# A change to a kernel

A Trainium2 kernel in raw Bass. Each change is traced through the code before it is run; then its result is given, and at the end why.

## The inputs

From the reference program:

~~~python
kernel_name = 'mk_gps_d2_gnn_r16_f355c3'
~~~

The reference program's inputs, by name, type and shape:

~~~text
x: float32 [625, 768]
src: int32 [10000]
dst: int32 [10000]
edge_type_3: int32 [10000]
node_type_3: int32 [625]
L0_gnn_node_emb: float32 [3, 128]
L0_gnn_w_rel1: float32 [3, 896, 896]
L0_gnn_w_root1: float32 [896, 896]
L0_gnn_b1: float32 [896]
L0_gnn_w_rel2: float32 [3, 896, 768]
L0_gnn_w_root2: float32 [896, 768]
L0_gnn_b2: float32 [768]
L0_gnn_w_rel3: float32 [3, 768, 768]
L0_gnn_w_root3: float32 [768, 768]
L0_gnn_b3: float32 [768]
L0_mix_W_qkv: float32 [768, 2304]
L0_mix_b_qkv: float32 [2304]
L0_mix_W_proj: float32 [768, 768]
L0_mix_b_proj: float32 [768]
L0_mix_random_features: float32 [256, 64]
L0_ffn_w_fc: float32 [192, 768]
L0_ffn_b_fc: float32 [192]
L0_ffn_w_proj: float32 [768, 192]
L0_ffn_b_proj: float32 [768]
L0_ffn_alpha_e: float32 [3]
L0_ffn_alpha_r: float32 [3]
L1_gnn_W: float32 [768, 768]
L1_gnn_b: float32 [768]
L1_mix_W_qkv: float32 [768, 2304]
L1_mix_W_proj: float32 [768, 768]
L1_mix_b_proj: float32 [768]
L1_mix_gamma: float32 [768]
L1_mix_beta: float32 [768]
L1_mix_random_features: float32 [256, 64]
L1_ffn_Wg_s: float32 [1, 768, 1536]
L1_ffn_Wu_s: float32 [1, 768, 1536]
L1_ffn_Wd_s: float32 [1, 1536, 768]
L1_ffn_Wg_r: float32 [8, 768, 1536]
L1_ffn_Wu_r: float32 [8, 768, 1536]
L1_ffn_Wd_r: float32 [8, 1536, 768]
L1_ffn_W_router: float32 [768, 8]
L1_ffn_expert_bias: float32 [8]
~~~

## The kernel

This version passes the check below. Parts that the changes do not touch are left out, as marked.

~~~python
from contextlib import ExitStack
import numpy as np
import concourse.bass as bass
from concourse import mybir
F32 = mybir.dt.float32
F32R = mybir.dt.float32r
BF16 = mybir.dt.bfloat16
F16 = mybir.dt.float16
I32 = mybir.dt.int32
U32 = mybir.dt.uint32
ALU = mybir.AluOpType
ACT = mybir.ActivationFunctionType
AX = mybir.AxisListType
P = 128
NODES = 625
TT = (NODES + P - 1) // P
TS = [min(P, NODES - P * t) for t in range(TT)]
ROWS = [(t, 0, P) for t in range(TT - 1)] + [(TT - 1, 0, 112), (TT - 1, 112, TS[TT - 1])]
HN = 314
NT = 2 * HN
D = 768
# ... lines 22 to 25 left out
EDGES = 10000
EP = 125
ET = EDGES // EP
# ... lines 29 to 40 left out
RING_SLOTS = 2
def weight_view(w):
    return w.rearrange("(k p) n -> p k n", p=P)
class Ring:
    def __init__(self, k):
        self.raw = k.sb("ring_raw", [P, RING_SLOTS, WE_GNN], F32)
# ... lines 47 to 50 left out
        self.lo_done = k.lasting_sem("ring_lo_done")
# ... lines 52 to 56 left out
        self.ring, self.chunks, self.base = ring, chunks, len(ring.parts)
# ... lines 58 to 63 left out
        kt, cols, _ = self.chunks[n]
        slot = (self.base + n) % RING_SLOTS
        return [b[:, slot, 0:kt * cols].rearrange("p (k c) -> p k c", c=cols) for b in (self.ring.hi, self.ring.lo)]
def load_chunk(sp, st, n):
    g, ring = st.base + n, st.ring
    kt, cols, parts = st.chunks[n]
    if g >= RING_SLOTS:
        sp.wait_ge(ring.lo_done, g - RING_SLOTS + 1)
    dst = ring.raw[:, g % RING_SLOTS, 0:kt * cols].rearrange("p (k c) -> p k c", c=cols)
    for c0, c1, src in parts:
        sp.dma_start(dst[:, :, c0:c1], src).then_inc(ring.loaded[g % RING_SLOTS], 16)
# ... lines 75 to 77 left out
def stream_loads(sp, st, first=RING_SLOTS):
# ... lines 79 to 82 left out
def ring_high(act, st, n):
    if n == len(st.chunks):
        act.wait_ge(*st.freed[n - RING_SLOTS])
        return ring_high(act, st.next, 0)
    if n >= RING_SLOTS:
        act.wait_ge(*st.freed[n - RING_SLOTS])
    g, ring = st.base + n, st.ring
    size = st.chunks[n][0] * st.chunks[n][1]
    act.wait_ge(ring.loaded[g % RING_SLOTS], ring.landed(g))
    act.activation(ring.hi[:, g % RING_SLOTS, 0:size], ring.raw[:, g % RING_SLOTS, 0:size], ACT.Copy).then_inc(ring.hi_done, 1)
def ring_low(dve, st, n):
    if n == len(st.chunks):
        return ring_low(dve, st.next, 0)
    g, ring = st.base + n, st.ring
    size = st.chunks[n][0] * st.chunks[n][1]
    raw, hi, lo = [b[:, g % RING_SLOTS, 0:size] for b in (ring.raw, ring.hi, ring.lo)]
    dve.wait_ge(ring.hi_done, g + 1)
    dve.tensor_tensor(lo, raw, hi.bitcast(F32), ALU.subtract).then_inc(ring.lo_done, 1)
# ... lines 101 to 105 left out
def attend_chunks(w_qkv):
    pw = weight_view(w_qkv)
    chunks = {}
    for c, n in enumerate(V_CHUNK):
        chunks[n] = (KD, 256, [(0, 256, pw[:, :, 2 * D + c * 256:2 * D + (c + 1) * 256])])
    for p, n in enumerate(PAIR_CHUNK):
        chunks[n] = (KD, 256, [(0, P, pw[:, :, p * P:(p + 1) * P]), (P, 2 * P, pw[:, :, D + p * P:D + (p + 1) * P])])
    return [chunks[n] for n in range(len(chunks))]
# ... lines 114 to 117 left out
def rgcn_chunks(w_rel, w_root):
    d_in, d_out = w_root.shape
    sides, chunks = (w_rel[0], w_rel[1], w_rel[2], w_root), []
    for c, w in column_cuts(d_out):
        for group in (sides[0:2], sides[2:4]) if w == P else [(m,) for m in sides]:
            chunks.append((d_in // P, w * len(group),
                           [(w * i, w * (i + 1), weight_view(m)[:, :, c:c + w]) for i, m in enumerate(group)]))
    return chunks
def split_product(pe, out, lhs, rhs, first, last):
    for i, (a, b) in enumerate(((0, 0), (0, 1), (1, 0))):
        mm = pe.matmul(out, lhs[a], rhs[b], start=(first and i == 0), stop=(last and i == 2))
    return mm
def split_product_wide(pe, bank_pair, lhs, rhs, first, last):
    for i, (a, b) in enumerate(((0, 0), (0, 1), (1, 0))):
# ... lines 132 to 150 left out
        ts = TS[t]
# ... lines 152 to 169 left out
def lead_values(k):
    return k.a[:].rearrange("p t d -> p (t d)")[:, 1024:1024 + TT * 256].rearrange("p (t n) -> p t n", n=256)
def phase_attend(k, name, second, rf=None):
    FUNC = ACT.Exp if second else ACT.Relu
    KV_SCALE = 1.0 / MF if second else 1.0 / (DH * MF)
    with ExitStack() as ctx:
        k.begin(ctx)
        st = k.streams[name]
# ... lines 178 to 202 left out
        else:
            bv, bq, bp = k.v_bias, k.qk_bias, k.out_bias
# ... lines 205 to 209 left out
        st.freed.update({n: (s["v_mm"], TT * (c + 1)) for c, n in enumerate(V_CHUNK)})
        st.freed.update({n: (s["qk_mm"], 2 * (p + 1)) for p, n in enumerate(PAIR_CHUNK)})
# ... lines 212 to 257 left out
        def _(pe):
            def values(c):
                pe.wait_ge(*st.split(V_CHUNK[c]))
                wh = st.views(V_CHUNK[c])
                for t in range(TT):
# ... lines 263 to 267 left out
                    elif second and i == TT + 1:
                        pe.wait_ge(s["v_lo"], 1)
                    elif i >= TT + 2:
                        pe.wait_ge(s["v_lo"] if second else s["v_f"], i - 1)
                    for j in range(KD):
                        mm = split_product(pe, value_bank(i)[0:TS[t], 0:256],
# ... lines 274 to 276 left out
            def project_unit(p, u):
# ... lines 278 to 281 left out
                if u == 0:
# ... lines 283 to 285 left out
                    elif p >= 2:
# ... lines 287 to 323 left out
            def features_q(p):
                for m in range(4):
                    i = p * 4 + m
                    if m == 0:
# ... lines 328 to 330 left out
                        elif second:
# ... lines 332 to 340 left out
                    hd, e = divmod(m, 2)
# ... lines 342 to 356 left out
                    elif m == 1:
# ... lines 358 to 375 left out
            def keys_values(p):
# ... lines 377 to 379 left out
                elif p >= 1:
# ... lines 381 to 383 left out
                for m in range(4):
                    hd, e = divmod(m, 2)
# ... lines 386 to 391 left out
            def attend(p):
# ... lines 393 to 396 left out
                for n, hd in enumerate((1, 0)):
# ... lines 398 to 437 left out
        def _(act):
            if second:
                act.dma_start(rfin, rf.rearrange("(a p) d -> p a d", p=P)).then_inc(s["rf_in"], 16)
            def v_high(i):
                c, t = divmod(i, TT)
# ... lines 443 to 446 left out
                elif i < TT:
                    act.wait_ge(s["v_mm"], i + 1)
                    src = lead_values(k)[0:TS[t], t, :]
# ... lines 450 to 476 left out
            for i in range(2 * TT):
                v_high(i)
                if i % TT == TT - 1:
                    ring_high(act, st, 2 + i // TT)
# ... lines 481 to 484 left out
            if second:
# ... lines 486 to 489 left out
                ring_high(act, st, 4)
            else:
                ring_high(act, st, 4)
# ... lines 493 to 496 left out
            for p in range(PAIRS):
                for t in range(TT):
# ... lines 499 to 502 left out
                    if second:
                        if t >= 2:
                            act.wait_ge(s["pk_lo"], i - 1)
                        elif p >= 1:
# ... lines 507 to 522 left out
                for m in range(4):
# ... lines 524 to 531 left out
                        else:
                            act.wait_ge(s["pk_lo"], TT * (p + 1))
                        act.activation(halves(pf[:, m % 2, :]), src, FUNC).then_inc(s["pq_f"], 1)
                    act.activation(halves(phiq[:, m, 0, :]), src, FUNC).then_inc(s["pq_hi"], 1)
                    if m == 0 and p + 1 < PAIRS and not second:
# ... lines 537 to 543 stand in the diff
                if second:
                    act.wait_ge(s["kv_mm"], p + 1)
                    if p >= 1:
                        act.wait_ge(s["kv_f"], p)
                    for hd in range(2):
# ... lines 549 to 553 left out
                else:
                    act.wait_ge(s["by_mm"], 2 * p + 1)
                    act.activation(by_value[:, 1, :], k.pair[1][:, 1, 0:MF], ACT.Copy).then_inc(s["by_act"], 1)
                    for n, hd in enumerate((1, 0)):
# ... lines 558 to 570 left out
                if second:
                    if p >= 1:
                        act.wait_ge(s["at_out"], p)
                    for n, hd in enumerate((1, 0)):
# ... lines 575 to 579 left out
                else:
                    for n, hd in enumerate((1, 0)):
# ... lines 582 to 585 left out
        def _(dve):
# ... lines 587 to 596 left out
            def v_low(i):
                c, t = divmod(i, TT)
# ... lines 599 to 602 left out
                elif i < TT:
                    src = lead_values(k)[0:TS[t], t, :]
# ... lines 605 to 647 left out
            ring_low(dve, st, 2)
            values(1)
            ring_low(dve, st, 3)
# ... lines 651 to 659 left out
            if second:
                v_low(2 * TT)
                v_low(2 * TT + 1)
                ring_low(dve, st, 4)
                for i in range(2 * TT + 2, 3 * TT):
                    v_low(i)
            else:
                ring_low(dve, st, 4)
                values(2)
            for p in range(PAIRS):
# ... lines 670 to 692 left out
                for m in range(4):
# ... lines 694 to 707 left out
                    if m == 1 and not second and p + 5 <= len(st.chunks):
                        ring_low(dve, st, p + 5)
                if second and p + 5 <= len(st.chunks):
                    ring_low(dve, st, p + 5)
# ... lines 712 to 725 left out
                else:
                    dve.wait_ge(s["by_mm"], 2 * p + 2)
                    dve.tensor_copy(by_value[:, 0, :], k.pair[1][:, 0, 0:MF]).then_inc(s["by_dve"], 1)
                    for n, hd in enumerate((1, 0)):
# ... lines 730 to 743 left out
                for n, hd in enumerate((1, 0) if not second else ()):
# ... lines 745 to 747 left out
                if second:
                    for n, hd in enumerate((1, 0)):
# ... lines 750 to 759 left out
def phase_project(k, name, src, dst, edge_type, node_emb, node_type):
    flat = k.psum[:].rearrange("p b n -> p (b n)")
    with ExitStack() as ctx:
        k.begin(ctx)
        st = k.streams[name]
        at = k.gnn[:, RELS * TT * NT:(RELS * TT + 2 * KD) * NT].rearrange("p (j a n) -> p j a n", j=KD, a=2)
        at_f = feature_major(k.a)
        raw = k.sb("count_raw", [P, 2, NT], F32)
# ... lines 768 to 779 left out
        cuts = np.cumsum([0, RELS * ET, 2 * (STEPS + 1), ET, STEPS + 1, STEPS, SW, NT, NT]).tolist()
        part = [slice(a, b) for a, b in zip(cuts, cuts[1:])]
        edges_i = spare[0:EP, part[0]].bitcast(I32).rearrange("p (i n) -> p i n", n=ET)
        ends = spare[0:EP, part[1]].rearrange("p (a n) -> p a n", a=2)
        kind = spare[0:EP, part[2]]
# ... lines 785 to 789 left out
        s = signals(k, name, (
            "chain", "t_hi", "t_lo", "proj_mm", "proj_out", "raw_loaded0", "raw_loaded1", "ones_f", "ones_r",
            "shift_made", "quot", "upper", "quot2", "low", "top_digit", "decoded", "over_made", "check_mm", "steps_made",
# ... lines 793 to 797 left out
        pieces = count_pieces()
# ... lines 799 to 803 left out
        def _(sp):
            def raw_tile(t):
# ... lines 806 to 809 left out
                sp.dma_start(raw[:, t % 2, :], k.raw_dram[:, t * NT:(t + 1) * NT]).then_inc(raw_loaded[t % 2], 16)
# ... lines 811 to 816 left out
            for i, e in enumerate((src, dst, edge_type)):
# ... lines 818 to 823 left out
        def _(pool):
            k.clear_last(pool)
            pool.iota(own[:], [[0, 1]], base=0, channel_multiplier=1,
                      allow_small_or_imprecise_dtypes=True).then_inc(s["own_made"], 1)
            pool.wait_ge(s["t_lo"], KD)
            pool.iota(iota_i, [[1, SW]], base=0, channel_multiplier=0).then_inc(s["iota_made"], 1)
        @block.tensor
        def _(pe):
# ... lines 832 to 841 left out
            def count_again():
# ... lines 843 to 845 left out
                with pe.Fori(0, steps) as g:
                    pe.wait_ge(s["added"], g * TT + TT + 1)
                    pe.wait_ge(s["hot"], g + 1)
                    for t, c0, c1, opens in pieces:
                        mm = pe.matmul(flat[:, c0:c1], src_hot[:, t * P:(t + 1) * P], dst_hot[:, c0 - t * NT:c1 - t * NT],
                                       start=opens, stop=True, skip_group_check=True)
                    mm.then_inc(s["tile_mm"], 1)
                return steps
            def first_tiles():
                pe.wait_ge(*st.split(0))
                wh = st.views(0)
                for j in range(KD):
                    pe.wait_ge(s["t_lo"], j + 1)
                    for t in range(PROJ_BANKS):
                        mm = split_product(pe, proj_bank(t)[0:TS[t], 0:256],
# ... lines 861 to 865 left out
            for c in range(3):
                pe.wait_ge(*st.split(c))
                wh = st.views(c)
                for t in range(TT):
# ... lines 870 to 874 left out
                    elif PROJ_BANK[i] in PROJ_BANK[:i]:
                        before = max(n for n in range(i) if PROJ_BANK[n] == PROJ_BANK[i])
                        pe.wait_ge(s["proj_out"], before + 1)
                    for j in range(KD):
                        mm = split_product(pe, proj_bank(i)[0:TS[t], 0:256],
# ... lines 880 to 892 left out
        def _(act):
            for t in range(KD):
                act.activation(at[:, t, 0, :], at_f[:, t, :], ACT.Copy).then_inc(s["t_hi"], 1)
            ring_high(act, st, 1)
# ... lines 897 to 900 left out
            for t in range(TT):
# ... lines 902 to 904 left out
                act.activation(quot[:, t % 2, :], raw[:, t % 2, :], ACT.Identity, bias=shift[:, 0:1],
# ... lines 906 to 911 left out
                if t == 2:
                    ring_high(act, st, 2)
# ... lines 914 to 917 left out
            ring_high(act, st, 3)
        @block.vector
        def _(dve):
# ... lines 921 to 927 left out
            def digits(t):
                up = upper[:, t % 2, :]
                dve.wait_ge(s["upper"], t + 1)
                dve.scalar_tensor_tensor(k.C[:, 0, t, :], up, -float(BASE), raw[:, t % 2, :], ALU.mult, ALU.add)\
                    .then_inc(s["low"], 1)
# ... lines 933 to 939 left out
            def decode(step):
                if step % 2 == 0:
                    upper_digits(step // 2)
                else:
                    digits(step // 2)
# ... lines 945 to 961 left out
            def edges_again():
# ... lines 963 to 969 left out
                for r in range(RELS):
                    dve.tensor_copy(ends[:, :, r * ET:(r + 1) * ET], edges_i[:, 0:2, :])
                link(dve.tensor_copy(kind, edges_i[:, 2, :]))
                for r in range(RELS):
                    dve.tensor_scalar(weight[:, r * ET:(r + 1) * ET], kind, float(r), None, ALU.is_equal)
# ... lines 975 to 992 left out
            def count_again():
# ... lines 994 to 997 left out
                with dve.Fori(0, steps) as g:
# ... lines 999 to 1001 left out
                    for t in range(TT):
                        c = k.C[:, bass.ds(slot, 1), t, :].rearrange("p a n -> p (a n)")
                        dve.scalar_tensor_tensor(c, c.bitcast(F32), keep[:, bass.ds(g, 1)], flat[:, t * NT:(t + 1) * NT],
# ... lines 1005 to 1016 left out
            ring_low(dve, st, 1)
            for step in range(EARLY):
                decode(step)
            for i in range(3 * TT):
# ... lines 1021 to 1030 left out
                if i in (TT, 2 * TT):
                    ring_low(dve, st, 1 + i // TT)
# ... lines 1033 to 1042 left out
def count_pieces():
    pieces, seen = [], set()
    for s in range(TT):
        c0 = s * NT
        while c0 < (s + 1) * NT:
            c1 = min((s + 1) * NT, (c0 // 512 + 1) * 512)
            pieces.append((s, c0, c1, c0 // 512 not in seen))
            seen.add(c0 // 512)
# ... lines 1051 to 1067 stand in the diff
def window_line(g):
    def start(n):
        return NODES * ((n + 0.5) / ET) ** 2 - WINDOW / 2
    slope = int((start(GROUP * g + GROUP - 1) - start(GROUP * g)) / (GROUP - 1) + 0.5)
    return int(np.floor(start(GROUP * g + (GROUP - 1) / 2) - slope * (GROUP - 1) / 2 + 0.5)), slope
def window_pieces(n):
# ... lines 1074 to 1085 stand in the diff
        k.begin(ctx)
        xn = k.sb("n0_xn", [P, TT, D], F32)
        edges_i = k.sb("n0_edges_i", [ET, 3, EP], I32)
        edges_r = k.sb("n0_edges_r", [ET, 3, EP], F32)
        zeros = k.sb("n0_zeros", [1, 512], BF16)
        edges_f = k.sb("n0_edges_f", [EP, 3, ET], F32)
        weight = k.sb("n0_edge_weight", [EP, 1 + RELS, ET], F32)
        iota_i = k.sb("n0_iota_i", [P, SW], I32)
        iota = k.sb("n0_iota", [P, SW], F16)
        begin_i = k.sb("n0_begin_i", [EP, ET], I32)
        begin = k.sb("n0_begin", [EP, ET], F32)
        within = k.sb("n0_within", [EP, ET], F16)
        away = k.sb("n0_away", [EP, 2, SW], F16)
        minus = k.sb("n0_minus", [EP, 2, ET], F32)
        src_hot = k.sb("n0_src_hot", [EP, UNROLL, SW], BF16)
        dst_hot = k.sb("n0_dst_hot", [EP, ET, WINDOW], BF16)
        raw = k.sb("n0_raw", [P, TT * NT], F32)
        s = signals(k, "n0", (
            "x_loaded", "small_in", "edges", "consts", "ones_made", "iota_made", "chain", "var_ready", "root_ready", "xn_ready", "turned",
            "hi_done", "lo_done", "lead_mm", "lead_f", "zeros_made", "edges_cast", "edges_turned", "begun", "weighed", "away", "hot", "act_hot", "strip", "tile_mm", "raw_act",
# ... lines 1106 to 1113 stand in the diff
                sp.dma_start(edges_i[:, i, :], e.rearrange("(j p) -> j p", p=EP)).then_inc(s["edges"], 16)
            for t, r0, r1 in ROWS:
                sp.dma_start(k.x[r0:r1, t, :], k.x_in[t * P + r0:t * P + r1, :]).then_inc(s["x_loaded"], 16)
            load_chunk(sp, k.streams["m0"], 0)
            sp.dma_start(k.v_bias[:], b_qkv[2 * D:3 * D].partition_broadcast(P)).then_inc(s["small_in"], 16)
            sp.dma_start(k.qk_bias[:], b_qkv[0:2 * D].rearrange("(j p) -> p j", p=P),
                         allow_slow_non_contiguous=True).then_inc(s["small_in"], 16)
            sp.dma_start(k.out_bias[:], b_proj.partition_broadcast(P)).then_inc(s["small_in"], 16)
# ... lines 1122 to 1128 stand in the diff
        def _(pool):
            pool.iota(iota_i[:], [[1, SW]], base=0, channel_multiplier=0).then_inc(s["iota_made"], 1)
            for g in range(ET // GROUP):
                first, slope = window_line(g)
                pool.iota(begin_i[:, g * GROUP:(g + 1) * GROUP], [[slope, GROUP]], base=first, channel_multiplier=0)\
# ... lines 1134 to 1138 left out
            pool.affine_select(out=k.ident[:], in_=k.ident[:], compare_op=ALU.not_equal, fill=1.0, base=0,
                               pattern=[[-1, P]], channel_multiplier=1).then_inc(s["consts"], 1)
        @block.vector
        def _(dve):
# ... lines 1143 to 1148 left out
            def strips(g):
                at = slice(g * GROUP, (g + 1) * GROUP)
                columns = iota[0:EP, 0:WINDOW].rearrange("p (o w) -> p o w", o=1).broadcast_to([EP, GROUP, WINDOW])
                places = within[:, at].rearrange("p (j o) -> p j o", o=1).broadcast_to([EP, GROUP, WINDOW])
                dve.tensor_tensor(dst_hot[:, at, :], columns, places, ALU.is_equal).then_inc(s["strip"], 1)
            def low(i):
                t, j0, j1 = X_TURNS[i]
                dve.wait_ge(s["hi_done"], i + 1)
                at = slice(t * P, t * P + TS[t])
                dve.tensor_tensor(k.xt[:, j0:j1, 1, at], x_turned(j0, j1, TS[t]), k.xt[:, j0:j1, 0, at].bitcast(F32),
                                  ALU.subtract).then_inc(s["lo_done"], 1)
            def lead_value(t):
# ... lines 1161 to 1167 stand in the diff
            dve.memset(k.mv[:], 1.0)
            dve.memset(k.bn[:], 0.0)
            dve.wait_ge(s["iota_made"], 1)
            dve.tensor_copy(iota[:], iota_i[:])
            dve.wait_ge(s["edges"], 48)
            dve.tensor_copy(edges_r[:], edges_i[:]).then_inc(s["edges_cast"], 1)
            dve.wait_ge(s["begun"], ET // GROUP)
# ... lines 1175 to 1186 left out
            for n in range(FIRST_HOTS):
# ... lines 1188 to 1190 left out
                    hot(n)
            dve.wait_ge(s["x_loaded"], 16 * len(ROWS))
            norm_stats(dve, link, k, k.x, k.mv)
            rsqrt_of_var(dve, link, k, s)
            for t in range(TT):
# ... lines 1196 to 1215 stand in the diff
                i = ON_ACT.index(n)
                if n >= UNROLL:
                    act.wait_ge(s["tile_mm"], n - UNROLL + 1)
                act.activation(away[:, i % 2, :], iota[0:EP, :], ACT.Abs, bias=minus[:, 0, n:n + 1]).then_inc(s["away"], 1)
                act.wait_ge(s["away"], i + 1)
                act.activation(src_hot[:, n % UNROLL, :], away[:, i % 2, :], ACT.Relu, bias=weight[:, 0, n:n + 1],
                               scale=minus[:, 1, n:n + 1]).then_inc(s["act_hot"], 1)
            def high(i):
                t, j0, j1 = X_TURNS[i]
                act.wait_ge(s["turned"], i + 1)
                act.activation(k.xt[:, j0:j1, 0, t * P:t * P + TS[t]], x_turned(j0, j1, TS[t]), ACT.Copy)\
                    .then_inc(s["hi_done"], 1)
            act.wait_ge(s["weighed"], 1)
            for n in ON_ACT:
                if n < FIRST_HOTS:
                    hot(n)
            ring_high(act, k.streams["m0"], 0)
            act.wait_ge(s["var_ready"], 1)
            act.activation(k.root[:], k.ve[:], ACT.Sqrt).then_inc(s["root_ready"], 1)
# ... lines 1235 to 1259 stand in the diff
                mm.then_inc(s["turned"], 1)
# ... lines 1261 to 1275 stand in the diff
                mm = pe.transpose(edges_t[:, i, :], edges_r[:, i, :], k.ident[0:ET, 0:ET])
            mm.then_inc(s["edges_turned"], 1)
            for n in range(ET):
                if n % GROUP == 0:
                    pe.wait_ge(s["strip"], n // GROUP + 1)
                if n in ON_ACT:
                    pe.wait_ge(s["act_hot"], ON_ACT.index(n) + 1)
# ... lines 1283 to 1297 stand in the diff
def rgcn_plan(d_out):
    cuts, jobs, chunk_of, y_of, y_jobs = column_cuts(d_out), [], {}, {}, []
    chunks = 0
    for c, (_, w) in enumerate(cuts):
        groups = [(0, 1), (2, 3)] if w == P else [(0,), (1,), (2,), (3,)]
        for group in groups:
            for i, r in enumerate(group):
                chunk_of[c, r] = (chunks, i * w)
            rels = [r for r in group if r < RELS]
            if rels:
                for i, r in enumerate(rels):
                    y_of[c, r] = (len(y_jobs), i * w)
                y_jobs.append((c, rels))
            chunks += 1
# ... lines 1312 to 1316 left out
def lead_products(pe, k, st, rows, ready):
    pe.wait_ge(*st.split(0))
    w = st.views(0)
    for t in range(LEAD_TILES):
        for j in range(ready):
            split_product(pe, k.banks[t][0:TS[t], 0:256], [rows(j)[:, a, t * P:t * P + TS[t]] for a in range(2)],
                          [v[:, j, :] for v in w], j == 0, False)
def phase_rgcn(k, name, h_in, h_out, d_in, d_out, bias, layer, led=0):
# ... lines 1325 to 1328 left out
    with ExitStack() as ctx:
        k.begin(ctx)
        st = k.streams[name]
# ... lines 1332 to 1334 left out
        part = room[:, (RELS + 2) * NT:(RELS + 3) * NT]
# ... lines 1336 to 1344 left out
        for kind, c, r in jobs:
# ... lines 1346 to 1349 left out
        for (c, r), (v, _) in y_of.items():
            y_read[v] = max(y_read.get(v, 0), g_at[c, r] + cuts[c][1] // P)
# ... lines 1352 to 1355 left out
        for job in jobs:
            n = chunk_of[job[1], job[2]][0]
            if job[0] != "G" and n not in seen:
                seen.add(n)
                if layer == 0 and n + 1 < len(st.chunks):
                    begins[job] = n + 1
        ends = {chunk_of[c, r][0]: (kind, c, r) for kind, c, r in jobs if kind != "G"}
        splits = {job: n + RING_SLOTS for n, job in ends.items() if n + RING_SLOTS <= len(st.chunks)}
# ... lines 1364 to 1385 left out
        def _(pe):
# ... lines 1387 to 1394 left out
            def embed_products(n):
                w = st.chunks[n][1]
# ... lines 1397 to 1399 left out
                for a, v in enumerate(st.views(n)):
# ... lines 1401 to 1405 left out
            for job in jobs:
                kind, c, r = job
                n, off = chunk_of[c, r]
                if kind == "Y":
# ... lines 1410 to 1412 left out
                    for t in range(TT):
# ... lines 1414 to 1416 left out
                        for j in range(led if i < LEAD_TILES else 0, full):
                            mm = split_product(pe, k.banks[i % 3][0:TS[t], 0:w],
# ... lines 1419 to 1430 left out
                for m in range(cuts[c][1] // P):
# ... lines 1432 to 1435 left out
                    elif layer == 0:
# ... lines 1437 to 1465 left out
        def _(act):
            def embed_high(n):
                w = st.chunks[n][1]
# ... lines 1469 to 1476 left out
            if not led:
                ring_high(act, st, 1)
            for job in jobs:
                kind, c, r = job
                if kind == "Y":
# ... lines 1482 to 1484 left out
                    for t in range(TT):
# ... lines 1486 to 1488 left out
                        if led and i == LEAD_TILES - 1:
                            ring_high(act, st, 1)
                        if t == EMBED_TILE and job in begins:
                            embed_high(begins[job])
                elif kind == "R" and job in begins:
                    embed_high(begins[job])
                if job in splits:
                    ring_high(act, st, splits[job])
# ... lines 1497 to 1502 left out
        def _(dve):
# ... lines 1504 to 1514 left out
            def embed_low(n):
                w = st.chunks[n][1]
# ... lines 1517 to 1522 left out
            if not led:
                ring_low(dve, st, 1)
            for job in jobs:
                kind, c, r = job
                if kind == "Y":
                    v, w = y_of[c, r][0], width(c, r)
                    for t in range(TT):
# ... lines 1530 to 1533 left out
                        if led and i == LEAD_TILES - 1:
                            ring_low(dve, st, 1)
                        if t == EMBED_TILE and job in begins:
                            embed_low(begins[job])
                        if layer == 0 and i in INVERSE_AT:
                            inverse(*divmod(INVERSE_AT.index(i), 2))
                    if job in splits:
                        ring_low(dve, st, splits[job])
                    continue
                ms = cuts[c][1] // P
                for m in range(ms):
# ... lines 1545 to 1553 left out
                    elif kind == "G":
# ... lines 1555 to 1564 left out
                    if m == ms - 1 and job in splits:
                        ring_low(dve, st, splits[job])
# ... lines 1567 to 1576 left out
        mm = pe.transpose(banks[j // 4][:, (j % 4) * P:(j % 4) * P + TS[t]], src[0:TS[t], j * P:(j + 1) * P],
                          k.ident[0:TS[t], 0:TS[t]])
    return mm
def turned_high(act, k, t, banks):
    for bank, (j0, j1) in zip(banks, ((0, 4), (4, KD))):
        src = bank[:, 0:(j1 - j0) * P].rearrange("p (j n) -> p j n", n=P)[:, :, 0:TS[t]]
        ins = act.activation(k.xt[:, j0:j1, 0, t * P:t * P + TS[t]], src, ACT.Copy)
    return ins
def turned_low(dve, k, t, banks):
    for bank, (j0, j1) in zip(banks, ((0, 4), (4, KD))):
        src = bank[:, 0:(j1 - j0) * P].rearrange("p (j n) -> p j n", n=P)[:, :, 0:TS[t]]
        at = slice(t * P, t * P + TS[t])
        ins = dve.tensor_tensor(k.xt[:, j0:j1, 1, at], src, k.xt[:, j0:j1, 0, at].bitcast(F32), ALU.subtract)
# ... lines 1590 to 1602 left out
assert all(r * e >= H_FF for r in RATIOS for e in EMBEDS)
# ... lines 1604 to 1609 left out
UNITS_H = ((0, CUT, 0), (0, CUT, 1), (CUT, NT, 0), (CUT, NT, 1))
LAST_ROWS = [("R", 0), ("R", 1), ("R", 2), ("G", 0), ("G", 1), ("G", 2), ("R", 3), ("R", 4), ("G", 3), ("G", 4)]
def phase_last_layer_ffn(k, name, h_in, bias, w_fc, b_fc, w_proj, b_proj, alpha_e, alpha_r, led):
# ... lines 1613 to 1616 left out
    with ExitStack() as ctx:
        k.begin(ctx)
        st = k.streams[name]
# ... lines 1620 to 1638 left out
        w0 = room[:, cut[0]:cut[1]].rearrange("p (a k h) -> p a k h", a=2, k=KD)
# ... lines 1640 to 1647 left out
        sq, hf, th = [[plain[0:HP, starts[u] + i * (c1 - c0):starts[u] + (i + 1) * (c1 - c0)]
                       for u, (c0, c1, _) in enumerate(UNITS_H)] for i in range(3)]
# ... lines 1650 to 1660 left out
        for n, (c, r) in enumerate((c, r) for kind, c, r in body if kind != "Y"):
            g_at.update({(c, r, t): TT * n + t for t in range(TT)})
        first_last = len(g_at)
        for n, (kind, t) in enumerate(LAST_ROWS):
# ... lines 1665 to 1682 left out
        def xn(t):
            return b[:] if t == 2 else early[:, t % 3, :]
        def prep_parts(n):
            if n < 3:
                return [(k.banks[7][:, jj * H_FF:(jj + 1) * H_FF], [w0[:, a, 2 * n + jj, :] for a in range(2)],
                         by_row[:, 2 * n + jj:2 * n + jj + 1]) for jj in range(2)]
            g, side = divmod(n - 3, 2)
            spans = [(i, c0, c1) for i, (c0, c1) in enumerate(SPANS) if (c0 >= CUT) == (side == 1)]
            return [(k.banks[7][0:HP, c0 - side * CUT:c1 - side * CUT], [w1[0:HP, a, g, c0:c1] for a in range(2)],
                     half[0:HP, i:i + 1]) for i, c0, c1 in spans]
# ... lines 1693 to 1707 left out
        def _(pool):
            k.clear_last(pool)
            ring_low(pool, st.next, 1)
        @block.tensor
        def _(pe):
# ... lines 1713 to 1747 left out
            def turn_node(t):
# ... lines 1749 to 1755 left out
                turn_into(pe, k, xn(t), t, turn_banks(t)).then_inc(s["turned"], 1)
            def hidden(u):
                c0, c1, g = UNITS_H[u]
# ... lines 1759 to 1785 left out
            def lead_values(t):
                pe.wait_ge(*st.next.split(0))
                pe.wait_ge(s["t2_lo"], t + 1)
                if t < 2:
                    pe.wait_ge(s["o_read"], 2 * TT - 1 + t)
                wh = st.next.views(0)
                for j in range(KD):
                    split_product(pe, k.banks[VALUE_LEADS[t]][0:TS[t], 0:256],
                                  [k.xt[:, j, a, t * P:t * P + TS[t]] for a in range(2)],
                                  [w[:, j, :] for w in wh], j == 0, j == KD - 1)
# ... lines 1796 to 1856 left out
        def _(act):
# ... lines 1858 to 1877 left out
            def high(t):
                act.wait_ge(s["turned"], t + 1)
                turned_high(act, k, t, turn_banks(t)).then_inc(s["t_hi"], 1)
            def hidden_in(u):
                c0, c1, g = UNITS_H[u]
# ... lines 1883 to 1886 left out
            def tanh(u):
                c0, c1, g = UNITS_H[u]
                act.wait_ge(s["g_in"], u + 1)
                act.activation(th[u], sq[u], ACT.Tanh, scale=GELU_C).then_inc(s["g_tanh"], 1)
            def hidden_high(u):
                c0, c1, g = UNITS_H[u]
                act.wait_ge(s["h_g"], u + 1)
                act.activation(h[0:HP, g, 0, c0:c1], hf[u], ACT.Copy).then_inc(s["h_hi"], 1)
# ... lines 1895 to 1912 left out
            for n, (kind, c, r) in enumerate(body):
                if n == 2:
                    degree_root()
                if kind == "Y":
                    v = y_at[c, r]
                    if v >= 2:
                        act.wait_ge(s["g_mm"], g_at[divmod(v - 2, RELS) + (TT - 1,)] + 1)
# ... lines 1920 to 1949 left out
            act.wait_ge(*st.freed[len(st.chunks) - 1])
# ... lines 1951 to 1961 left out
        def _(dve):
# ... lines 1963 to 2029 left out
            def low(t):
                dve.wait_ge(s["t_hi"], t + 1)
                turned_low(dve, k, t, turn_banks(t)).then_inc(s["t_lo"], 1)
# ... lines 2033 to 2035 left out
            def cubic(u):
                c0, c1, g = UNITS_H[u]
# ... lines 2038 to 2040 left out
            def gated(u):
                c0, c1, g = UNITS_H[u]
# ... lines 2043 to 2045 left out
            def hidden_low(u):
                c0, c1, g = UNITS_H[u]
# ... lines 2048 to 2161 left out
        second = lambda j: hb[:, j, :, :]
# ... lines 2163 to 2167 left out
def phase_mix_out(k, name, b_proj, gamma, beta, x_src, bias, router, shared):
    UNITS = 3 * TT
    BANKS = 6
    with ExitStack() as ctx:
        k.begin(ctx)
        st = k.streams[name]
# ... lines 2174 to 2266 left out
        def _(act):
# ... lines 2268 to 2282 left out
            def high(t):
                act.wait_ge(s["turned"], t + 1)
                turned_high(act, k, t, turn_banks(t)).then_inc(s["xt_hi"], 1)
# ... lines 2286 to 2324 left out
        def _(dve):
# ... lines 2326 to 2391 left out
            def low(t):
                dve.wait_ge(s["xt_hi"], t + 1)
                turned_low(dve, k, t, turn_banks(t)).then_inc(s["xt_lo"], 1)
# ... lines 2395 to 2459 left out
def phase_router_shared(k, name, wg, wu, wd, routed):
# ... lines 2461 to 2463 left out
    with ExitStack() as ctx:
# ... lines 2465 to 2492 left out
        before = k.sb(f"{name}_before", [P, 2, EXPERTS + 1], F32)
# ... lines 2494 to 2523 left out
        X_PARTS = ((0, 4, k.banks[7]), (4, KD, k.banks[6]))
# ... lines 2525 to 2536 left out
        def split_low(dve, i):
            dve.wait_ge(s["hi_done"], i + 1)
            dve.tensor_tensor(wlo[:, i % SPL, :], shared_raw(k, i), whi[:, i % SPL, :].bitcast(F32), ALU.subtract)\
                .then_inc(s["lo_done"], 1)
        @block.sync
        def _(sp):
            src = shared_sources(wg, wu, wd, 0)
            for i in range(1, CH):
                if i >= RAW:
                    sp.wait_ge(s["lo_done"], i - RAW + 1)
# ... lines 2547 to 2549 left out
            for i in (5, 0, 1, 2, 3, 4):
                free = ((i + 1) * CH_ELEMS - 1) // WE_MOE
                if free < RAW:
                    sp.wait_ge(s["lo_done"], CH - RAW + (free + 1))
# ... lines 2554 to 2557 left out
        def _(pool):
# ... lines 2559 to 2561 left out
            pool.iota(spare_i[:], [[1, 1]], base=SPARE, channel_multiplier=1).then_inc(s["iota_made"], 1)
# ... lines 2563 to 2572 left out
        def _(pe):
# ... lines 2574 to 2605 left out
            def gate_up(f):
# ... lines 2607 to 2609 left out
                for g, pair in ((0, gate_pair(f)), (1, up_pair(f))):
# ... lines 2611 to 2614 left out
                    if m == 0:
                        pe.wait_ge(s["lo_done"], 2 * c + g + 1)
# ... lines 2617 to 2621 left out
            def down(c):
                pe.wait_ge(s["lo_done"], 5 + c)
# ... lines 2624 to 2711 left out
        def _(dve):
# ... lines 2713 to 2824 left out
            def gathered_low(part):
                j0, j1, bank = X_PARTS[part]
                dve.wait_ge(s["x_hi"], part + 1)
                dve.tensor_tensor(k.xg[:, j0:j1, 1, :], bank[:, 0:(j1 - j0) * BLK].rearrange("p (q n) -> p q n", n=BLK),
                                  k.xg[:, j0:j1, 0, :].bitcast(F32), ALU.subtract).then_inc(s["x_lo"], 1)
# ... lines 2830 to 2838 left out
            def low(f):
                dve.wait_ge(s["h_hi"], f + 1)
                dve.tensor_tensor(ht[:, f, 1, :], hf[:, f % 2, :], ht[:, f, 0, :].bitcast(F32),
                                  ALU.subtract).then_inc(s["h_lo"], 1)
# ... lines 2843 to 2885 left out
CH_ELEMS = KD // 2 * CH_COLS
# ... lines 2887 to 2893 left out
RAWS = 6
# ... lines 2895 to 2906 left out
        c, part = divmod(i, 4)
# ... lines 2908 to 2917 left out
def phase_routed_experts(k, name, routed, shared):
    with ExitStack() as ctx:
        k.begin(ctx)
        raw = [k.moe_raw[:, r * CH_ELEMS:(r + 1) * CH_ELEMS] for r in range(RAWS)]
# ... lines 2922 to 2956 left out
        X_PARTS = ((0, 4, k.banks[7]), (4, KD, k.banks[6]))
# ... lines 2958 to 2964 left out
        def wait_low(eng, j, i):
            eng.wait_ge(s["lo_done"], j * NC + (i + 1 + RAWS))
        def wait_raw_free(eng, j, i):
            eng.wait_ge(s["lo_done"], j * NC + (i + 1))
        def wait_used(eng, j, i):
            eng.wait_ge(s["used"], j * NC + (i + 1 + RING))
        def take_wait(eng):
            eng.sem_inc(s["turn"], 1)
            eng.wait_ge(s["turn"], 1)
# ... lines 2974 to 3050 left out
        def _(act):
            def weight_high(j, i):
# ... lines 3053 to 3055 left out
                act.activation(whi[:, slot, :], raw[i % RAWS], ACT.Copy).then_inc(s["hi_done"], 1)
# ... lines 3057 to 3063 left out
            def gathered_high(j, part):
                j0, j1, bank = X_PARTS[part]
# ... lines 3066 to 3141 left out
        def _(dve):
            def low(j, i):
                dve.wait_ge(s["hi_done"], j * NC + (i + 1))
                dve.tensor_tensor(wlo[:, i % RING, :], raw[i % RAWS], whi[:, i % RING, :].bitcast(F32), ALU.subtract)\
                    .then_inc(s["lo_done"], 1)
# ... lines 3147 to 3154 left out
            def gathered_low(j, part):
                j0, j1, bank = X_PARTS[part]
                dve.wait_ge(s["x_hi"], 2 * j + (part + 1))
                dve.tensor_tensor(xg[:, j0:j1, 1, :], bank[:, 0:(j1 - j0) * BLK].rearrange("p (q n) -> p q n", n=BLK),
                                  xg[:, j0:j1, 0, :].bitcast(F32), ALU.subtract).then_inc(s["x_lo"], 1)
# ... lines 3160 to 3247 left out
        def _(pe):
            def turn_gathered(part):
                j0, j1, bank = X_PARTS[part]
# ... lines 3251 to 3406 left out
def phase_shared_last(k, name, wg, wu, wd, out):
    SPL = 3
    CH = 6
    with ExitStack() as ctx:
# ... lines 3411 to 3413 left out
        after, between = RING * CH_ELEMS + SPL * WE_MOE, SPL * WE_MOE
# ... lines 3415 to 3424 left out
        def raw(i):
            return k.moe_raw[:, (i % RAW) * WE_MOE:(i % RAW + 1) * WE_MOE]
        def wait_low(eng, i):
            if i >= 1:
                eng.wait_ge(s["lo_done"], i)
# ... lines 3430 to 3436 left out
        def _(sp):
            def load(i):
                wait_low(sp, i - RAW)
                sp.dma_start(raw(i).rearrange("p (k c) -> p k c", c=GC), src[i]).then_inc(loaded[i], 16)
# ... lines 3441 to 3506 left out
        def _(act):
            def split_high(i):
# ... lines 3509 to 3511 left out
                act.activation(whi[:, i % SPL, :], raw(i), ACT.Copy).then_inc(s["hi_done"], 1)
# ... lines 3513 to 3527 left out
        def _(dve):
            def split_low(i):
                dve.wait_ge(s["hi_done"], i)
                dve.tensor_tensor(wlo[:, i % SPL, :], raw(i), whi[:, i % SPL, :].bitcast(F32), ALU.subtract)\
                    .then_inc(s["lo_done"], 1)
# ... lines 3533 to 3605 left out
def build(nc, I, out):
    with ExitStack() as ctx:
        k = Kit(nc, ctx)
        k.x_in = I["x"]
        psum = ctx.enter_context(nc.psum_tensor("psum", [P, 8, 512], F32))
        k.psum = psum
        k.banks = [psum[:, b, :] for b in range(8)]
# ... lines 3613 to 3634 left out
        k.streams = {
            "m0": Stream(ring, attend_chunks(I["L0_mix_W_qkv"])),
            "p0": Stream(ring, square_chunks(I["L0_mix_W_proj"])),
            "g1": Stream(ring, rgcn_chunks(I["L0_gnn_w_rel1"], I["L0_gnn_w_root1"])),
            "g2": Stream(ring, rgcn_chunks(I["L0_gnn_w_rel2"], I["L0_gnn_w_root2"])),
            "g3": Stream(ring, rgcn_chunks(I["L0_gnn_w_rel3"], I["L0_gnn_w_root3"])),
# ... lines 3641 to 3644 left out
        for st, after in zip(in_order, in_order[1:]):
# ... lines 3646 to 3651 left out
            k.v_bias = k.sb("v_bias", [P, D], F32)
# ... lines 3653 to 3673 left out
    for name, value in inputs.items():
# ... lines 3675 to 3681 left out
~~~

## The check

Each version is built for the chip and then run in the instruction-level simulator with its race detector on. The run must end, and the outputs must be finite and agree with the reference within bounds. A version can fail by a data race, a semaphore race, a deadlock, NaN or inf, wrong values, a read of memory that it has not written, or a refusal by the build. The simulator fills memory that was never written with NaN and refuses most reads of bytes that still belong to an earlier tile.

## Change 1, to the kernel above

~~~diff
--- before.py
+++ after.py
@@ -537,7 +537,7 @@
                         qk_high(p + 1, KEYS, (1,))
                     if m == 0 and p + 1 < PAIRS and second:
                         squares(p + 1, KEYS)
-                    if m == 0 and not second and p + 5 <= len(st.chunks):
+                    if m == 1 and not second and p + 5 <= len(st.chunks):
                         ring_high(act, st, p + 5)
                 if second and p + 5 <= len(st.chunks):
                     ring_high(act, st, p + 5)
@@ -1051,17 +1051,19 @@
             c0 = c1
     return pieces
 X_TURNS = [(t, j0, j1) for t in range(TT) for j0, j1 in ((0, 4), (4, KD))]
-LEAD_STEPS = [step for t in range(TT) for step in (("turn", 2 * t), ("turn", 2 * t + 1), ("value", t))]
-LEAD_AT = 28
-LEAD_EVERY = 3
-LOW_AFTER = 8
-assert LEAD_AT + LEAD_EVERY * (len(LEAD_STEPS) - 1) + LOW_AFTER <= ET - 1
-def lead_step(n):
-    i, rest = divmod(n - LEAD_AT, LEAD_EVERY)
-    return LEAD_STEPS[i] if 0 <= i < len(LEAD_STEPS) and rest == 0 else (None, 0)
 FIRST_HOTS = 24
 ACT_LEAD = 6
-RAW_CUT = 2048
+LOW_AFTER = 5
+LEAD_STEPS = {FIRST_HOTS - 1: [("turn", 0), ("turn", 1)], FIRST_HOTS + 1: [("value", 0)]}
+for t in range(1, TT):
+    for i, step in enumerate((("turn", 2 * t), ("turn", 2 * t + 1), ("value", t))):
+        LEAD_STEPS[FIRST_HOTS + 6 * t - 3 + 2 * i] = [step]
+SPLIT_HIGH_AT, SPLIT_LOW_AT = 40, 50
+def lead_steps(n):
+    return LEAD_STEPS.get(n, [])
+CUT_DST = 304
+UPPER_AT = 3 * 512
+LEAD_BANKS = 3
 WINDOW = 96
 GROUP = 8
 ON_ACT = [n for n in range(ET) if n % 4 == 3]
@@ -1074,12 +1076,16 @@
     first, slope = window_line(n // GROUP)
     w0, pieces = first + slope * (n % GROUP), []
     for t in range(TT):
-        c0, end = t * NT + max(0, w0), t * NT + min(NT, w0 + WINDOW)
-        while c0 < end:
-            c1 = min(end, (c0 // 512 + 1) * 512)
-            pieces.append((t, c0, c1, c0 - t * NT - w0))
-            c0 = c1
+        for d0, d1, base in ((0, CUT_DST, t * CUT_DST), (CUT_DST, NT, UPPER_AT + t * (NT - CUT_DST))):
+            c0, end = base + max(d0, w0) - d0, base + min(d1, w0 + WINDOW) - d0
+            while c0 < end:
+                c1 = min(end, (c0 // 512 + 1) * 512)
+                pieces.append((t, c0, c1, c0 - base + d0 - w0))
+                c0 = c1
     return pieces
+FIRST_UPPER = min(n for n in range(ET) for _, c0, _, _ in window_pieces(n) if c0 >= UPPER_AT)
+assert max(LEAD_STEPS) < FIRST_UPPER
+assert max(LEAD_STEPS) + LOW_AFTER < ET
 def phase_start(k, src, dst, edge_type, b_qkv, b_proj, rf):
     flat = k.psum[:].rearrange("p b n -> p (b n)")
     with ExitStack() as ctx:
@@ -1106,8 +1112,16 @@
             "raw_dve"))
         block = ctx.enter_context(k.nc.Block())
         edges_t = k.banks[7][0:EP, 0:3 * ET].rearrange("p (i n) -> p i n", n=ET)
+        def lead_bank(t):
+            return k.banks[3 + t % LEAD_BANKS]
+        def counted(part):
+            if part == 0:
+                return flat[:, 0:TT * CUT_DST].rearrange("p (t d) -> p t d", t=TT)
+            return flat[:, UPPER_AT:UPPER_AT + TT * (NT - CUT_DST)].rearrange("p (t d) -> p t d", t=TT)
+        def raw_part(part):
+            return raw[:].rearrange("p (t d) -> p t d", t=TT)[:, :, CUT_DST * part:CUT_DST if part == 0 else NT]
         def x_turned(j0, j1, ts):
-            return k.banks[7][:, 0:(j1 - j0) * P].rearrange("p (j n) -> p j n", n=P)[:, :, 0:ts]
+            return k.banks[7 if j0 == 0 else 6][:, 0:(j1 - j0) * P].rearrange("p (j n) -> p j n", n=P)[:, :, 0:ts]
         @block.sync
         def _(sp):
             for i, e in enumerate((src, dst, edge_type)):
@@ -1122,7 +1136,7 @@
             sp.dma_start(k.features_in[:], rf.rearrange("(a p) d -> p a d", p=P)).then_inc(s["small_in"], 16)
             for n in range(1, LEAD_CHUNKS):
                 load_chunk(sp, k.streams["m0"], n)
-            sp.wait_ge(s["raw_act"], RAW_CUT // 1024)
+            sp.wait_ge(s["raw_act"], 1)
             sp.wait_ge(s["raw_dve"], 1)
             sp.dma_start(k.raw_dram, raw[:]).then_inc(k.raw_saved, 16)
         @block.gpsimd
@@ -1161,7 +1175,7 @@
                 if t == 0:
                     dve.wait_ge(s["small_in"], 64)
                 dve.wait_ge(s["lead_mm"], t + 1)
-                dve.tensor_tensor(lead_values(k)[0:TS[t], t, :], k.banks[7][0:TS[t], 0:256], k.v_bias[0:TS[t], 0:256], ALU.add)\
+                dve.tensor_tensor(lead_values(k)[0:TS[t], t, :], lead_bank(t)[0:TS[t], 0:256], k.v_bias[0:TS[t], 0:256], ALU.add)\
                     .then_inc(s["lead_f"], 1)
             dve.memset(zeros[:], 0.0).then_inc(s["zeros_made"], 1)
             dve.memset(k.xt[:, :, :, NODES:NT].bitcast(F32), 0.0)
@@ -1196,20 +1210,23 @@
                 ts = TS[t]
                 dve.tensor_scalar(xn[0:ts, t, :], k.x[0:ts, t, :], k.mv[0:ts, t, 0:1], k.rstd[0:ts, t:t + 1],
                                   ALU.subtract, ALU.mult).then_inc(s["xn_ready"], 1)
+            low(0)
+            low(1)
             ring_low(dve, k.streams["m0"], 0)
             for n in range(FIRST_HOTS, ET):
                 if n % GROUP == 0:
                     strips(n // GROUP)
                 if n not in ON_ACT:
                     hot(n)
-                kind, i = lead_step(n - LOW_AFTER)
-                if kind == "turn":
-                    low(i)
-                elif kind == "value":
-                    lead_value(i)
-            ring_low(dve, k.streams["m0"], 1)
+                if n == SPLIT_LOW_AT:
+                    ring_low(dve, k.streams["m0"], 1)
+                for kind, i in lead_steps(n - LOW_AFTER) if n - LOW_AFTER >= FIRST_HOTS else ():
+                    if kind == "turn":
+                        low(i)
+                    else:
+                        lead_value(i)
             dve.wait_ge(s["tile_mm"], ET)
-            dve.tensor_copy(raw[:, RAW_CUT:TT * NT], flat[:, RAW_CUT:TT * NT]).then_inc(s["raw_dve"], 1)
+            dve.tensor_copy(raw_part(1), counted(1)).then_inc(s["raw_dve"], 1)
         @block.scalar
         def _(act):
             def hot(n):
@@ -1235,25 +1252,23 @@
             for n in range(FIRST_HOTS - ACT_LEAD, ET):
                 if n + ACT_LEAD in ON_ACT and n + ACT_LEAD >= FIRST_HOTS:
                     hot(n + ACT_LEAD)
-                kind, i = lead_step(n)
-                if kind == "turn":
-                    high(i)
-            ring_high(act, k.streams["m0"], 1)
+                if n == SPLIT_HIGH_AT:
+                    ring_high(act, k.streams["m0"], 1)
+                for kind, i in lead_steps(n):
+                    if kind == "turn":
+                        high(i)
             act.wait_ge(s["tile_mm"], ET)
             act.wait_ge(s["small_in"], 64)
-            for c in range(0, RAW_CUT, 1024):
-                act.activation(raw[:, c:c + 1024], flat[:, c:c + 1024], ACT.Copy).then_inc(s["raw_act"], 1)
+            act.activation(raw_part(0), counted(0), ACT.Copy).then_inc(s["raw_act"], 1)
         @block.tensor
         def _(pe):
             def turn(i):
                 t, j0, j1 = X_TURNS[i]
                 pe.wait_ge(s["xn_ready"], t + 1)
-                if i >= 1:
-                    pe.wait_ge(s["lo_done"], i)
+                if i >= 2:
+                    pe.wait_ge(s["lo_done"], i - 1)
                 else:
                     pe.wait_ge(s["hot"], 1)
-                if i % 2 == 0 and t >= 1:
-                    pe.wait_ge(s["lead_f"], t)
                 for j in range(j0, j1):
                     mm = pe.transpose(k.banks[7][:, (j - j0) * P:(j - j0) * P + TS[t]], xn[0:TS[t], t, j * P:(j + 1) * P],
                                       k.ident[0:TS[t], 0:TS[t]])
@@ -1261,15 +1276,19 @@
             def lead_value(t):
                 pe.wait_ge(*k.streams["m0"].split(0))
                 pe.wait_ge(s["lo_done"], 2 * t + 2)
+                if t >= LEAD_BANKS:
+                    pe.wait_ge(s["lead_f"], t - LEAD_BANKS + 1)
                 wh = k.streams["m0"].views(0)
                 for j in range(KD):
-                    mm = split_product(pe, k.banks[7][0:TS[t], 0:256],
+                    mm = split_product(pe, lead_bank(t)[0:TS[t], 0:256],
                                        [k.xt[:, j, a, t * P:t * P + TS[t]] for a in range(2)],
                                        [w[:, j, :] for w in wh], j == 0, j == KD - 1)
                 mm.then_inc(s["lead_mm"], 1)
+            def clear(banks):
+                for b in banks:
+                    pe.matmul(k.banks[b], zeros[:, 0:P], zeros[:], start=True, stop=False, skip_group_check=True)
             pe.wait_ge(s["zeros_made"], 1)
-            for b in range(7):
-                pe.matmul(k.banks[b], zeros[:, 0:P], zeros[:], start=True, stop=False, skip_group_check=True)
+            clear(range(0, 3))
             pe.wait_ge(s["consts"], 2)
             pe.wait_ge(s["edges_cast"], 1)
             for i in range(3):
@@ -1283,15 +1302,18 @@
                 else:
                     pe.wait_ge(s["hot"], n + 1 - len([m for m in ON_ACT if m < n]))
                 u = n % UNROLL
+                if n == FIRST_UPPER:
+                    pe.wait_ge(s["lead_f"], TT)
+                    clear(range(3, 7))
                 for t, c0, c1, h0 in window_pieces(n):
                     mm = pe.matmul(flat[:, c0:c1], src_hot[:, u, t * P:(t + 1) * P], dst_hot[:, n, h0:h0 + c1 - c0],
                                    start=False, stop=n == ET - 1, skip_group_check=True)
                 mm.then_inc(s["tile_mm"], 1)
-                kind, i = lead_step(n)
-                if kind == "turn":
-                    turn(i)
-                elif kind == "value":
-                    lead_value(i)
+                for kind, i in lead_steps(n):
+                    if kind == "turn":
+                        turn(i)
+                    else:
+                        lead_value(i)
 EMB_ROWS = 32 + RELS
 TYPE_ROWS = 96 + RELS
 STEPS = RELS * ET
~~~

### Trace

1. The diff, hunk by hunk:
   - Relu attend, scalar queue: `ring_high(p + 5)` moves from m == 0 to m == 1.
   - Lead constants: `LEAD_STEPS` becomes a dict. `CUT_DST = 304`, `UPPER_AT = 1536` and `LEAD_BANKS = 3` are new.
   - `window_pieces` gets a split layout, and `FIRST_UPPER` with its asserts is new.
   - Helpers: `lead_bank` (banks 3 to 5), `counted`, `raw_part`, and `x_turned` on bank 7 or 6.
   - Sync waits `raw_act` 1.
   - Vector: lead value source, `low(0)`/`low(1)` before the loop, ring split at n == 50, upper copy.
   - Scalar: ring split at 40, a list of turns, one lower copy.
   - Tensor: `turn` waits `lo_done` i - 1 from i == 2, and the `lead_f` wait goes. `lead_value` changes bank and wait. Clears become 0..2, then 3..6 at `FIRST_UPPER`.

2. Attend move. The vector queue already splits p + 5 at m == 1, waiting `hi_done` g + 1. The scalar side now issues it one m later. For a cycle, scalar m == 1 would have to need something issued after that vector split. The waits in the vector m == 0 and m == 1 bodies are left out. The printed lines show both queues placing the split at the same m, so they show no cycle.

3. Lead schedule by hand. The keys are 23: turns 0 and 1; 25: value 0; then t = 1: 27, 29, 31; t = 2: 33, 35, 37; t = 3: 39, 41, 43; t = 4: 45, 47, 49. The maximum is 49, and 49 + 5 = 54 < 80 satisfies the second assert.

4. `FIRST_UPPER`. Group 48..55: the start difference is 625/6400 * (55.5² - 48.5²) = 71.1, and dividing by 7 and rounding gives slope 10. First is floor(216.06 - 35 + 0.5) = 181. An upper piece exists when w0 + 96 > 304, so w0 > 208. n = 50 gives 201 and n = 51 gives 211, so `FIRST_UPPER` = 51 > 49. The first assert holds.

5. PSUM layout. Lower columns are 0 to 5 * 304 = 1520, in banks 0 to 2. Upper width is 628 - 304 = 324, so columns run from 1536 to 3156, in banks 3 to 6. A piece stops at each multiple of 512. Bank 7 is outside both. `counted(0)` is 5 by 304 and `raw_part(0)` is 5 by 304; part 1 is 5 by 324 on both sides. The shapes agree, and `raw` keeps its old layout.

6. Does the wait at n = 51 deadlock? PE waits `lead_f` 5 with `tile_mm` at 51. Vector issues value 4 at n = 54, after hots 52, 53 and 54. The scalar hot waits `tile_mm` n - UNROLL + 1, and hot 54 under the same form would need 55 - UNROLL. `UNROLL` and the vector hot are left out. Any UNROLL of 4 or more closes this. Value 1 at n = 31 waits `lo_done` 4, and low(3) comes at vector n = 34 with `tile_mm` at 32; the same bound suffices.

7. Lead banks. value(3) reuses bank 3 and waits `lead_f` 1, which is vector's read of value 0. value(4) waits 2. The later clear of banks 3..6 waits `lead_f` 5, so all lead reads precede it.

8. `turn` and `x_turned`. The reader's view is `k.banks[7 if j0 == 0 else 6]`. The writer's line, kept as context in the diff, is `mm = pe.transpose(k.banks[7][:, (j - j0) * P:(j - j0) * P + TS[t]], ...)`. Does any line send the odd turns to bank 6? The loop over j names bank 7 for both halves. No.

9. First trip, n = 23 on PE. turn(0) waits `xn_ready` 1 and `hot` 1, writes bank 7 columns 0 to 511 and raises `turned` to 1. turn(1) follows at once. Here i = 1, so `if i >= 2` is false and its waits are again `xn_ready` 1 and `hot` 1, both already met. It writes bank 7 columns 0 to 255 and raises `turned` to 2.

10. Against that, scalar high(0) waits `turned` 1 and reads bank 7 columns 0 to 511. Vector low(0) waits `hi_done` 1 and reads the same columns. Could anything place those reads before turn(1)? The old line `if i >= 1: pe.wait_ge(s["lo_done"], i)` did; it is gone for i = 1. Could anything place them after turn(1)? They wait only for count 1. The two sides are unordered on the same bytes. The Trainium skill's PSUM page adds that TensorE writing while ScalarE or VectorE reads the same bank and quadrant is a collision error, unarbitrated by the chip.

11. Middle trip. turn(3) at n = 29 waits `lo_done` 2, while low(2), the reader of turn 2 in bank 7, raises `lo_done` to 3. The two-bank distance is thus applied to one physical bank, and the overlap recurs. At the last odd turn, i = 9 waits `lo_done` 8, while low(8) raises it to 9. Same gap.

12. Bank 6 contents. high(1) waits `turned` 2 and reads bank 6 columns 0 to 255. PE has cleared only banks 0..2 by then; edge transposes used bank 7; leads use 3..5; bank 6 is cleared only at n = 51. Within this phase no printed line writes bank 6 before that read. It would bring unwritten data into `k.xt`. This fault is second, since high(1) stands after high(0) on the scalar queue and waits for turn(1) to finish.

13. Final copies. Both wait `tile_mm` 80, and `counted(0)` ends at column 1520 while `counted(1)` starts at 1536, so the two readers use different banks. Sync waits for both counts of 1 before the store. This closes.

14. Weighing. The overlap of turn(1) with high(0) and low(0) on bank 7 has no ordering on any schedule and arises at the first pair of turns. The unwritten read of bank 6 is equally certain but comes later. The forecast is a data race, with an unwritten read as the alternative first report.

Verdict before the run: it fails with a data race (chance of passing: 2 in 100).

### Result

The version failed with a data race.

~~~text
PsumBankConflict: PSUM bank conflict (core 0): Activation READ(psum) and the earlier PE WRITE(psum) both use PSUM bank 7, partitions 0-31, and nothing orders them: the earlier instruction is PE instruction #132 and engine Activation is only synchronized with PE instructions through #130.
Prior Instruction I-593 :  PE Matmult out=[dt.float32@psum_set+3712:[[4096, 128], [1, 128]]] in=[dt.float32@ident_set:[[128, 128], [1, 128]], dt.float32@n0_xn_set+640:[[3840, 128], [1, 128]]] start_tensor_calc=True stop_tensor_calc=True is_transpose=True tile_size=(128, 128) tile_position=(0, 0)  update:S[n0_turned]++1
Current Instruction I-350 : ACT Activation wait:S[n0_turned]>=1 out=[dt.float32r@xt_sb_set:[[7536, 128], [1256, 4], [1, 128]]] in=[dt.float32@psum_set+3584:[[4096, 128], [1, 512]], 0, 1, 0] func=ActivationFunctionType.Copy  update:S[n0_hi_done]++1
~~~

## Trying a fix

Steps 8 to 10 found it. PE #132 writes `psum_set+3712`, bank 7 column 128: the second transpose of turn(1). Activation I-350 is high(0), whose `n0_turned>=1` covers PE only through #130, the end of turn(0). The transposes must follow `x_turned`, which also mends step 12.

~~~diff
--- before.py
+++ after.py
@@ -1271,5 +1271,5 @@
                     pe.wait_ge(s["hot"], 1)
                 for j in range(j0, j1):
-                    mm = pe.transpose(k.banks[7][:, (j - j0) * P:(j - j0) * P + TS[t]], xn[0:TS[t], t, j * P:(j + 1) * P],
+                    mm = pe.transpose(k.banks[7 if j0 == 0 else 6][:, (j - j0) * P:(j - j0) * P + TS[t]], xn[0:TS[t], t, j * P:(j + 1) * P],
                                       k.ident[0:TS[t], 0:TS[t]])
                 mm.then_inc(s["turned"], 1)
~~~

Even turns now use bank 7 and odd turns bank 6, so the wait `lo_done` i - 1 covers the previous reader of the same bank. Bank 6 is first written by turn(1), and its clear at n = 51 waits `lead_f` 5, which vector raises after low(9). The remaining risk is a deadlock through the left-out `UNROLL` and hot waits, or a hidden fault in the moved attend split; both look unlikely. Chance of passing: 88 in 100.

The patched version passed the check.

The run confirms that matching the writer to the readers' banks closes the fault. It is a cure and gives up nothing of the change. By the printed waits, returning the readers to bank 7 with the old `lo_done` wait would also remove this conflict, though no run tried it, and it would undo the alternation. The forecast's view of `UNROLL`, the hot waits and the attend move rested partly on left-out lines; no run tested those hunks alone, and the patched version was not run on a chip.

## Why change 1 failed

The rule, from the Trainium skill's PSUM page: a TensorE write and a ScalarE or VectorE access to one bank and quadrant must be kept apart in time. Before the change, `if i >= 1: pe.wait_ge(s["lo_done"], i)` did that between successive turns in the one shared bank. On a chip, an overlap gives error 1004 and mostly wrong reads, and turn(1) could also overwrite turn(0)'s values before they are read.

The trace in hindsight. The forecast was right, and steps 8 to 10 decided it. The recounts hold: n = 51 for `FIRST_UPPER`, upper columns ending at 3156, and an `UNROLL` of 4 or more as sufficient for step 6.

Step 2 rested on left-out waits and step 6 on the unprinted `UNROLL` and vector hot. The patched version's pass shows no deadlock from either in the simulator, and no conflict from the lead bank reuse of step 7. The unwritten read of bank 6 in step 12 was a second fault in the printed code that no run reached. The patched version does not have it, since its odd turns write bank 6.

To carry over. When a change spreads a PSUM buffer over two banks and lengthens its reuse wait from one turn back to two, check that the writer's operand, not only the readers' view, alternates banks.
